# A change to a kernel

A Trainium2 kernel in Tile. Each change is traced through the code before it is run; then its result is given, and at the end why.

## The kernel

This version passes the check below.

~~~python
from contextlib import ExitStack
import concourse.bass as bass
import concourse.tile as tile
from concourse import mybir
from concourse._compat import with_exitstack
from concourse.masks import make_identity
F32 = mybir.dt.float32
F32R = mybir.dt.float32r
I32 = mybir.dt.int32
AF = mybir.ActivationFunctionType
ALU = mybir.AluOpType
AX = mybir.AxisListType
P = 128
EPS = 1e-5
@with_exitstack
def kernel_body(
    ctx: ExitStack,
    tc: tile.TileContext,
    x: bass.AP,
    Wq: bass.AP,
    Wk: bass.AP,
    Wv: bass.AP,
    Wg: bass.AP,
    Ws: bass.AP,
    Wo: bass.AP,
    g_norm: bass.AP,
    gate_w: bass.AP,
    up_w: bass.AP,
    down_w: bass.AP,
    gate_scale: bass.AP,
    up_scale: bass.AP,
    down_scale: bass.AP,
    out: bass.AP,
):
    nc = tc.nc
    B, T, D = x.shape
    DK = M = 64
    DV = 128
    H = Wq.shape[1] // DK
    FF = gate_w.shape[1]
    NT = T // P
    KC = D // P
    HG = 2
    NG = H // HG
    HM = HG * M
    HV = HG * DV
    NFC = FF // P
    QSCALE = DK ** -0.5
    const = ctx.enter_context(tc.tile_pool(name="const", bufs=1))
    resid = ctx.enter_context(tc.tile_pool(name="resid", bufs=1))
    wpool = ctx.enter_context(tc.tile_pool(name="wpool", bufs=2))
    one = ctx.enter_context(tc.tile_pool(name="one", bufs=1))
    two = ctx.enter_context(tc.tile_pool(name="two", bufs=2))
    dram = ctx.enter_context(tc.tile_pool(name="dram", bufs=1, space=bass.MemoryType.DRAM))
    ps = ctx.enter_context(tc.tile_pool(name="ps", bufs=2, space=bass.MemoryType.PSUM))
    ps1 = ctx.enter_context(tc.tile_pool(name="ps1", bufs=1, space=bass.MemoryType.PSUM))
    x1 = [resid.tile([P, NT, D], F32, tag=f"x1_{b}", name=f"x1_{b}") for b in range(B)]
    def load_x(b, split):
        src = x[b].rearrange("(n p) d -> p n d", p=P)
        if split:
            for n in range(NT):
                (nc.scalar if n % 2 else nc.sync).dma_start(x1[b][:, n, :], src[:, n, :])
        else:
            nc.sync.dma_start(x1[b], src)
    WCOLS = 3 * KC * HM + 2 * KC * HV + HG * D
    def cut(w, start, chunks, width):
        return w[:, start : start + chunks * width].rearrange("p (c n) -> p c n", c=chunks)
    def load_attn_weights(g):
        w = wpool.tile([P, WCOLS], F32, tag="w", name=f"wa_{g}")
        v, at = {}, 0
        for nm, src, width in (("s", Ws, HM), ("k", Wk, HM), ("q", Wq, HM), ("v", Wv, HV), ("g", Wg, HV)):
            v[nm] = cut(w, at, KC, width)
            at += KC * width
            nc.sync.dma_start(
                v[nm], src[:, g * width : (g + 1) * width].rearrange("(c p) n -> p c n", p=P)
            )
        v["o"] = cut(w, at, HG, D)
        nc.sync.dma_start(v["o"], Wo[g * HV : (g + 1) * HV, :].rearrange("(c p) n -> p c n", p=P))
        return v
    rounded = [
        dram.tile([P, 3, D], F32, tag=f"rounded_{c}", name=f"rounded_{c}") for c in range(NFC)
    ]
    CH = 3
    HOMES = (
        [("st", "kT", "qT"), ("e", "kn", "okT"), ("eT", "ok", "rzT")],
        [("v", "wT"), ("sg", "a0"), ("og", "a1")],
    )
    fw = {}
    def load_ffn_buffer(c0):
        w = wpool.tile([P, CH, 3, D], F32R, tag="w", name=f"wf_{c0}")
        for k in range(CH):
            nc.sync.dma_start(w[:, k].bitcast(F32), rounded[c0 + k])
            fw[c0 + k] = tuple(w[:, k, m, :] for m in range(3))
    def load_ffn_homes(c0, homes):
        for c, tags in enumerate(homes, c0):
            parts = []
            for tag in tags:
                n = 2 if len(tags) == 2 and not parts else 1
                m = len(parts)
                w = one.tile([P, n, D], F32R, tag=tag, name=f"wf_{c}_{m}")
                nc.sync.dma_start(w.bitcast(F32), rounded[c][:, m : m + n, :])
                parts += [w[:, i, :] for i in range(n)]
            fw[c] = tuple(parts)
    aw = {}
    load_x(0, True)
    aw[0] = load_attn_weights(0)
    for b in range(1, B):
        load_x(b, False)
    aw[1] = load_attn_weights(1)
    ident = const.tile([P, P], F32, tag="ident", name="ident")
    make_identity(nc, ident)
    tri = const.tile([P, P], F32, tag="tri", name="tri")
    nc.gpsimd.memset(tri, 1.0)
    nc.gpsimd.affine_select(
        out=tri,
        in_=tri,
        compare_op=ALU.is_ge,
        fill=0.0,
        base=0,
        pattern=[[1, P]],
        channel_multiplier=-1,
    )
    mhalf = const.tile([P, NT * HG], F32, tag="mhalf", name="mhalf")
    nc.gpsimd.memset(mhalf, -0.5)
    dsc = const.tile([P, D], F32, tag="dsc", name="dsc")
    NS = 2 * NFC + 1
    srow = const.tile([NS, P], F32, tag="srow", name="srow")
    scol = const.tile([P, NS], F32, tag="scol", name="scol")
    gwh = const.tile([P, 1], F32, tag="gwh", name="gwh")
    def load_scales():
        nc.gpsimd.dma_start(dsc, down_scale.partition_broadcast(P))
        nc.gpsimd.dma_start(srow[0:NFC, :], gate_scale.rearrange("(c p) -> c p", p=P))
        nc.gpsimd.dma_start(srow[NFC : 2 * NFC, :], up_scale.rearrange("(c p) -> c p", p=P))
        nc.gpsimd.dma_start(srow[2 * NFC : NS, :], g_norm.rearrange("(c p) -> c p", p=P))
    def scale_columns():
        pt = ps.tile([P, 512], F32, tag="tr", name="ps_scol")
        nc.tensor.transpose(pt[:, :NS], srow, ident[:NS, :NS])
        nc.vector.tensor_copy(scol, pt[:, :NS])
        nc.vector.tensor_scalar_mul(gwh, scol[:, 2 * NFC : NS], 0.5)
    xnT = [None] * B
    xlo = [None] * B
    def layernorm_T(b, which):
        src = x1[b]
        split = which == 2
        dst = resid.tile([P, KC, T], F32R if split else F32, tag=f"xnT_{b}", name=f"xnT{which}_{b}")
        low = resid.tile([P, KC, T], F32R, tag=f"xlo_{b}", name=f"xlo_{b}") if split else None
        stats = two.tile([P, NT, 6], F32, tag="stats", name=f"stats{which}_{b}")
        mv = two.tile([P, NT, 2], F32, tag="mv", name=f"mv{which}_{b}")
        rstd = two.tile([P, NT], F32, tag="rstd", name=f"rstd{which}_{b}")
        parts = [slice(n, n + 1) for n in range(NT)] if (b, which) == (0, 1) else [slice(0, NT)]
        def measure(part):
            for n in range(NT)[part]:
                nc.vector.bn_stats(stats[:, n, :], src[:, n, :])
                nc.vector.bn_aggr(mv[:, n, :], stats[:, n, :])
            nc.vector.tensor_scalar_add(rstd[:, part], mv[:, part, 1], EPS)
            nc.gpsimd.tensor_tensor(rstd[:, part], rstd[:, part], mhalf[:, part], ALU.pow)
        xn = {}
        def normalise(n):
            if n < len(parts):
                measure(parts[n])
            if 0 < n <= NT:
                n -= 1
                xn[n] = two.tile([P, D], F32, tag="xn", name=f"xn{which}_{b}_{n}")
                nc.vector.tensor_scalar(
                    xn[n], src[:, n, :], mv[:, n, 0:1], rstd[:, n : n + 1], ALU.subtract, ALU.mult
                )
        def step(n):
            pt = ps.tile([P, KC, P], F32, tag="tr", name=f"ps_xn{which}_{b}_{n}")
            for c in range(KC):
                nc.tensor.transpose(pt[:, c, :], xn[n][:, c * P : (c + 1) * P], ident)
            normalise(n + 3)
            cols = slice(n * P, (n + 1) * P)
            nc.scalar.copy(dst[:, :, cols], pt)
            if split:
                nc.vector.tensor_tensor(
                    low[:, :, cols], pt, dst[:, :, cols].bitcast(F32), ALU.subtract
                )
        for n in range(3):
            normalise(n)
        xnT[b], xlo[b] = dst, low
        return [lambda n=n: step(n) for n in range(NT)]
    steps = []
    def next_step():
        if steps:
            steps.pop(0)()
    def project_T(w, b, col0, name):
        pp = ps.tile([P, T], F32, tag="proj", name=name)
        for c in range(KC):
            nc.tensor.matmul(
                pp, w[:, c, col0 : col0 + P], xnT[b][:, c, :], start=(c == 0), stop=(c == KC - 1)
            )
        return pp
    def project_block(pp, w, b, half, r):
        n = 2 * half + r
        for c in range(KC):
            nc.tensor.matmul(
                pp[:, r, :],
                xnT[b][:, c, n * P : (n + 1) * P],
                w[:, c, :],
                start=(c == 0),
                stop=(c == KC - 1),
            )
    def transpose_4(src, name):
        pt = ps.tile([P, NT, P], F32, tag="tr", name=name)
        for n in range(NT):
            s = src[:, n, :] if len(src.shape) == 3 else src[:, n * P : (n + 1) * P]
            nc.tensor.transpose(pt[:, n, :], s, ident)
        return pt
    def diagonal_blocks(lT, rT, name):
        pa = [ps.tile([P, NT, P], F32, tag="att", name=f"ps_{name}_{h}") for h in range(HG)]
        for n in range(NT):
            cols = slice(n * P, (n + 1) * P)
            for h in range(HG):
                rows = slice(h * M, (h + 1) * M)
                nc.tensor.matmul(pa[h][:, n, :], lT[rows, cols], rT[rows, cols], start=True, stop=True)
        blocks = []
        for h in range(HG):
            a = one.tile([P, NT, P], F32, tag=f"a{h}", name=f"{name}_{h}")
            nc.vector.tensor_tensor(a, pa[h], tri.unsqueeze(1).to_broadcast([P, NT, P]), ALU.mult)
            blocks.append(a)
        return blocks
    def add_up(state, pt):
        nc.vector.tensor_copy(state[:, 0, :], pt[:, 0, :])
        for n in range(1, NT - 1):
            nc.vector.tensor_tensor(state[:, n, :], pt[:, n, :], state[:, n - 1, :], ALU.add)
    def states(left, right, width, name):
        pt = ps.tile([P, NT - 1, width], F32, tag="tr", name=name)
        for n in range(NT - 1):
            for h in range(HG):
                nc.tensor.matmul(
                    pt[h * M : (h + 1) * M, n, :],
                    left[:, n, h * M : (h + 1) * M],
                    right[:, n, h * width : (h + 1) * width],
                    start=True,
                    stop=True,
                )
        return pt
    NH = NT * HG
    LAST = f"{NG - 1}_{B - 1}"
    def attention_unit(g, b, before, beside):
        u = f"{g}_{b}"
        w = aw[g]
        pp = project_T(w["s"], b, 0, f"ps_s_{u}")
        st = one.tile([P, T], F32, tag="st", name=f"st_{u}")
        nc.vector.tensor_scalar(st, pp, 32.0, -32.0, ALU.min, ALU.max)
        eT = one.tile([P, T], F32, tag="eT", name=f"eT_{u}")
        nc.scalar.activation(eT, st, AF.Exp)
        pp = project_T(w["k"], b, 0, f"ps_k_{u}")
        kT = one.tile([P, T], F32, tag="kT", name=f"kT_{u}")
        nc.scalar.copy(kT, pp)
        rzT = one.tile([P, T], F32, tag="rzT", name=f"rzT_{u}")
        nc.vector.tensor_tensor_scan(rzT, eT, eT, 0.0, ALU.add, ALU.max)
        nc.vector.reciprocal(rzT, rzT)
        pp = project_T(w["q"], b, 0, f"ps_q_{u}")
        qT = one.tile([P, T], F32, tag="qT", name=f"qT_{u}")
        nc.scalar.mul(qT, pp, QSCALE)
        pt = transpose_4(eT, f"ps_e_{u}")
        e = one.tile([P, NT, HM], F32, tag="e", name=f"e_{u}")
        nc.vector.tensor_copy(e, pt)
        pt = transpose_4(kT, f"ps_kn_{u}")
        kn = one.tile([P, NT, HM], F32, tag="kn", name=f"kn_{u}")
        nc.scalar.copy(kn, pt)
        v = one.tile([P, NT, HV], F32, tag="v", name=f"v_{u}")
        pp = ps.tile([P, 2, HV], F32, tag="proj", name=f"ps_v_{u}_0")
        project_block(pp, w["v"], b, 0, 0)
        project_block(pp, w["v"], b, 0, 1)
        nc.scalar.copy(v[:, 0:2, :], pp)
        pt = states(kn, e, M, f"ps_sk_{u}")
        sk = one.tile([P, NT - 1, M], F32, tag="sk", name=f"sk_{u}")
        for work in beside:
            work()
        add_up(sk, pt)
        a = diagonal_blocks(kT, qT, f"a_{u}")
        pp = ps.tile([P, 2, HV], F32, tag="proj", name=f"ps_v_{u}_1")
        project_block(pp, w["v"], b, 1, 0)
        project_block(pp, w["v"], b, 1, 1)
        nc.scalar.copy(v[:, 2:4, :], pp)
        next_step()
        if before is not None:
            oT = one.tile([P, HG, T], F32, tag="oT", name=f"oT_{u}")
            transpose_output(oT, *before, 0)
        pok = ps1.tile([P, T], F32, tag="acc", name=f"ps_ok_{u}")
        for n in range(1, NT):
            cols = slice(n * P, (n + 1) * P)
            for h in range(HG):
                rows = slice(h * M, (h + 1) * M)
                nc.tensor.matmul(
                    pok[rows, cols], sk[rows, n - 1, :], qT[rows, cols], start=(n == 1), stop=False
                )
        for n in range(NT):
            for h in range(HG):
                rows = slice(h * M, (h + 1) * M)
                nc.tensor.matmul(
                    pok[rows, n * P : (n + 1) * P],
                    e[:, n, rows],
                    a[h][:, n, :],
                    start=False,
                    stop=(n == NT - 1),
                )
        okT = one.tile([P, T], F32, tag="okT", name=f"okT_{u}")
        nc.vector.tensor_tensor(okT, pok, rzT, ALU.mult)
        psv = states(e, v, DV, f"ps_sv_{u}")
        sv = one.tile([P, NT - 1, DV], F32, tag="sv", name=f"sv_{u}")
        add_up(sv, psv)
        next_step()
        sg = one.tile([P, NT, HV], F32, tag="sg", name=f"sg_{u}")
        def gate(half, pp):
            th = two.tile([P, 2, HV], F32, tag="ez", name=f"th_{u}_{half}")
            nc.scalar.activation(th, pp, AF.Tanh, scale=0.5)
            nc.vector.scalar_tensor_tensor(
                sg[:, 2 * half : 2 * half + 2, :], th, 1.0, pp, ALU.add, ALU.mult
            )
        pg = [ps.tile([P, 2, HV], F32, tag="proj", name=f"ps_g_{u}_{half}") for half in range(2)]
        project_block(pg[0], w["g"], b, 0, 0)
        pt = transpose_4(okT, f"ps_okn_{u}").rearrange("p n (h m) -> p (n h) m", m=M)
        mx = two.tile([P, NH], F32, tag="mx", name=f"mx_{u}")
        nc.vector.tensor_reduce(mx, pt, AX.X, ALU.max)
        ok = one.tile([P, NH, M], F32, tag="ok", name=f"ok_{u}")
        nc.vector.tensor_tensor(ok, pt, mx.unsqueeze(2).to_broadcast([P, NH, M]), ALU.subtract)
        nc.scalar.activation(ok, ok, AF.Exp)
        sm = two.tile([P, NH], F32, tag="sm", name=f"sm_{u}")
        nc.vector.tensor_reduce(sm, ok, AX.X, ALU.add)
        nc.vector.scalar_tensor_tensor(sm, sm, EPS, sm, ALU.mult, ALU.mult)
        project_block(pg[0], w["g"], b, 0, 1)
        gate(0, pg[0])
        if before is not None:
            transpose_output(oT, *before, 1)
        project_block(pg[1], w["g"], b, 1, 0)
        pt = transpose_4(ok.rearrange("p (n h) m -> p n (h m)", h=HG), f"ps_w_{u}")
        wT = one.tile([P, T], F32, tag="wT", name=f"wT_{u}")
        nc.vector.tensor_tensor(wT, pt.rearrange("p n t -> p (n t)"), rzT, ALU.mult)
        project_block(pg[1], w["g"], b, 1, 1)
        gate(1, pg[1])
        bb = diagonal_blocks(eT, wT, f"b_{u}")
        next_step()
        if before is not None:
            project_output(before[0], before[1], oT)
        else:
            next_step()
        po = ps1.tile([P, HG, NT, DV], F32, tag="acc", name=f"ps_ov_{u}")
        for n in range(1, NT):
            for h in range(HG):
                rows = slice(h * M, (h + 1) * M)
                nc.tensor.matmul(
                    po[:, h, n, :],
                    wT[rows, n * P : (n + 1) * P],
                    sv[rows, n - 1, :],
                    start=(n == 1),
                    stop=False,
                )
        for h in range(HG):
            for n in range(NT):
                nc.tensor.matmul(
                    po[:, h, n, :],
                    bb[h][:, n, :],
                    v[:, n, h * DV : (h + 1) * DV],
                    start=False,
                    stop=(n == NT - 1),
                )
        og = one.tile([P, HG, NT, DV], F32, tag="og", name=f"og_{u}")
        for h in range(HG):
            nc.scalar.activation(og[:, h], po[:, h], AF.Square)
        rs = two.tile([P, HG, NT], F32, tag="rs", name=f"rs_{u}")
        nc.vector.tensor_reduce(rs, og, AX.X, ALU.add)
        nc.vector.scalar_tensor_tensor(
            rs, rs, 1.0 / DV, sm.rearrange("p (n h) -> p h n", h=HG), ALU.mult, ALU.add
        )
        nc.gpsimd.tensor_tensor(rs, rs, mhalf.rearrange("p (h n) -> p h n", h=HG), ALU.pow)
        nc.vector.tensor_tensor(og, po, rs.unsqueeze(3).to_broadcast([P, HG, NT, DV]), ALU.mult)
        nc.gpsimd.tensor_tensor(og, og, sg.rearrange("p n (h v) -> p h n v", h=HG), ALU.mult)
        return g, b, og
    def transpose_output(oT, g, b, og, h):
        pt = transpose_4(og[:, h], f"ps_oT_{g}_{b}_{h}")
        nc.scalar.activation(oT[:, h, :], pt.rearrange("p n t -> p (n t)"), AF.Copy, scale=gwh)
    def project_output(g, b, oT):
        u = f"{g}_{b}"
        for n in range(NT):
            pp = ps.tile([P, D], F32, tag="proj", name=f"ps_o_{u}_{n}")
            for h in range(HG):
                nc.tensor.matmul(
                    pp,
                    oT[:, h, n * P : (n + 1) * P],
                    aw[g]["o"][:, h, :],
                    start=(h == 0),
                    stop=(h == HG - 1),
                )
            nc.vector.tensor_tensor(x1[b][:, n, :], x1[b][:, n, :], pp, ALU.add)
            if n == 1 and u != LAST:
                next_step()
        if b == B - 1:
            if g + 2 < NG:
                aw[g + 2] = load_attn_weights(g + 2)
            else:
                load_ffn_buffer((g + 2 - NG) * 2 * CH)
    QMAX = 464.0
    BIG = 3.0e38
    to_round = [(c, m) for c in range(NFC) for m in range(3)]
    staged = []
    def stage():
        if to_round:
            c, m = to_round.pop(0)
            cols = slice(c * P, (c + 1) * P)
            w = two.tile([P, D], F32, tag="qw", name=f"qw_{c}_{m}")
            if m < 2:
                src = (gate_w, up_w)[m][:, cols].rearrange("(c p) n -> p c n", p=P)
                nc.sync.dma_start(w.rearrange("p (c n) -> p c n", n=P), src)
            else:
                nc.sync.dma_start(w, down_w[cols, :])
            staged.append((c, m, w))
    def quantize():
        if not staged:
            return
        c, m, w = staged.pop(0)
        stage()
        a = one.tile([P, D], F32, tag="qa", name=f"qa_{c}_{m}")
        t = one.tile([P, D], F32, tag="qt", name=f"qt_{c}_{m}")
        nc.vector.tensor_scalar(t.bitcast(I32), w.bitcast(I32), 0x7FFFFFFF, None, ALU.bitwise_and)
        nc.vector.tensor_scalar(a.bitcast(I32), w.bitcast(I32), 0x7F800000, None, ALU.bitwise_and)
        nc.vector.tensor_scalar(t, t, QMAX, BIG, ALU.is_gt, ALU.mult)
        nc.vector.scalar_tensor_tensor(a, a, 2.0 ** -6, t, ALU.max, ALU.max)
        nc.vector.scalar_tensor_tensor(t, a, 1.5 * 2.0 ** 20, w, ALU.mult, ALU.add)
        q = one.tile([P, D], F32, tag="qq", name=f"qq_{c}_{m}")
        nc.vector.scalar_tensor_tensor(q, a, -1.5 * 2.0 ** 20, t, ALU.mult, ALU.add)
        nc.sync.dma_start(rounded[c][:, m, :], q)
    def project_split(w, b, name):
        pp = ps.tile([P, T], F32, tag="proj", name=name)
        for c in range(KC):
            for x in (xnT[b], xlo[b]):
                nc.tensor.matmul(
                    pp,
                    w[:, c * P : (c + 1) * P],
                    x[:, c, :],
                    start=(c == 0 and x is xnT[b]),
                    stop=(c == KC - 1 and x is xlo[b]),
                )
        return pp
    def ffn_hidden(b, c):
        u = f"{b}_{c}"
        gs = scol[:, c : c + 1]
        us = scol[:, NFC + c : NFC + c + 1]
        pg = project_split(fw[c][0], b, f"ps_fg_{u}")
        act = two.tile([P, T], F32, tag="ez", name=f"act_{u}")
        nc.scalar.activation(act, pg, AF.Silu, scale=gs)
        pu = project_split(fw[c][1], b, f"ps_fu_{u}")
        h = two.tile([P, T], F32, tag="h", name=f"h_{u}")
        nc.vector.scalar_tensor_tensor(h, pu, us, act, ALU.mult, ALU.mult)
        hi = two.tile([P, T], F32R, tag="qw", name=f"hi_{u}")
        nc.scalar.copy(hi, h)
        lo = one.tile([P, T], F32R, tag=("qa", "qt")[c % 2], name=f"lo_{u}")
        nc.vector.tensor_tensor(lo, h, hi.bitcast(F32), ALU.subtract)
        return hi, lo
    def ffn_down(b, c, parts, sums):
        def end(n):
            y = two.tile([P, D], F32, tag="xn", name=f"y_{b}_{n}")
            nc.vector.tensor_tensor(y, sums[n], dsc, ALU.mult)
            add = nc.vector if b == B - 1 and n % 2 else nc.gpsimd
            add.tensor_tensor(x1[b][:, n, :], x1[b][:, n, :], y, ALU.add)
            nc.sync.dma_start(out[b, n * P : (n + 1) * P, :], x1[b][:, n, :])
        for n in (2, 3, 0, 1):
            for k in range(2):
                nc.tensor.matmul(
                    sums[n],
                    parts[k][:, n * P : (n + 1) * P],
                    fw[c][2],
                    start=(c == 0 and k == 0),
                    stop=(c == NFC - 1 and k == 1),
                )
            if c == NFC - 1 and n > 1:
                end(n)
        if c == NFC - 1:
            for n in range(2):
                end(n)
    EVERY = {
        mybir.EngineType.PE,
        mybir.EngineType.DVE,
        mybir.EngineType.Activation,
        mybir.EngineType.Pool,
        mybir.EngineType.SP,
    }
    with tc.manual_schedule(engines=EVERY):
        for step in layernorm_T(0, 1):
            step()
        before = None
        for g in range(NG):
            for b in range(B):
                beside = []
                if g == 0 and b + 1 < B:
                    beside = [lambda: steps.extend(layernorm_T(b + 1, 1))]
                    if b == 0:
                        beside.append(load_scales)
                elif g == NG - 1 and b >= 2:
                    beside = [lambda: steps.extend(layernorm_T(b - 2, 2))]
                elif 0 < g < NG - 1:
                    beside = [quantize] * (2 if b % 2 else 1)
                if (g, b) == (0, B - 1):
                    beside = [stage]
                before = attention_unit(g, b, before, beside)
                if before[:2] == (0, 0):
                    scale_columns()
        assert not to_round and not staged
        prev = None
        for b in range(B):
            for c in range(NFC):
                h = ffn_hidden(b, c)
                if (b, c) == (0, 0):
                    load_ffn_homes(CH, HOMES[0])
                if (b, c) == (0, 1):
                    steps += layernorm_T(B - 2, 2)
                    oT = one.tile([P, HG, T], F32, tag="oT", name="oT_last")
                    for head in range(HG):
                        transpose_output(oT, *before, head)
                if (b, c) == (0, 2):
                    project_output(before[0], before[1], oT)
                    load_ffn_homes(3 * CH, HOMES[1])
                if (b, c) == (0, 6):
                    steps += layernorm_T(B - 1, 2)
                if prev is not None:
                    pb, pc, parts = prev
                    if pc == 0:
                        acc = ps1.tile([P, 2, D], F32, tag="acc", name=f"ps_fd_{pb}")
                        sums = [acc[:, n, :] for n in range(2)]
                        sums += [
                            ps.tile([P, D], F32, tag="att", name=f"ps_fe_{pb}_{n}") for n in range(2)
                        ]
                    ffn_down(pb, pc, parts, sums)
                if b == 0 and c > 1:
                    next_step()
                prev = (b, c, h)
        ffn_down(*prev, sums)
_INS = [
    "L0_attn_hidden_states",
    "L0_attn_Wq",
    "L0_attn_Wk",
    "L0_attn_Wv",
    "L0_attn_Wg",
    "L0_attn_Ws",
    "L0_attn_Wo",
    "L0_attn_g_norm_weight",
    "L0_ffn_gate_w",
    "L0_ffn_up_w",
    "L0_ffn_down_w",
    "L0_ffn_gate_scale",
    "L0_ffn_up_scale",
    "L0_ffn_down_scale",
]
_OUTS = [((4, 512, 512), "float32")]
def kernel(**inputs):
    import numpy as _np
    import concourse.bacc as _bacc
    import concourse.tile as _tile
    from concourse import mybir as _mybir
    from concourse.bass_utils import run_bass_kernel_spmd as _run
    nc = _bacc.Bacc("TRN2", target_bir_lowering=False, num_devices=1)
    arrays, args = {}, []
    for name in _INS:
        a = _np.ascontiguousarray(inputs[name])
        arrays[f"in_{name}_dram"] = a
        args.append(nc.dram_tensor(f"in_{name}_dram", a.shape, _mybir.dt.from_np(a.dtype), kind="ExternalInput").ap())
    for i, (shape, dtype) in enumerate(_OUTS):
        dt = _mybir.dt.from_np(_np.dtype(dtype))
        args.append(nc.dram_tensor(f"out_{i}_dram", shape, dt, kind="ExternalOutput").ap())
    with _tile.TileContext(nc) as tc:
        kernel_body(tc, *args)
    r = _run(nc, [arrays], core_ids=[0])
    got = tuple(r.results[0][f"out_{i}_dram"] for i in range(len(_OUTS)))
    return got[0]
~~~

## The check

Each version is built for the chip and then run in the instruction-level simulator with its race detector on. The run must end, and the outputs must be finite and agree with the reference within bounds. A version can fail by a data race, a semaphore race, a deadlock, NaN or inf, wrong values, a read of memory that it has not written, or a refusal by the build. The simulator fills memory that was never written with NaN and refuses most reads of bytes that still belong to an earlier tile. Tile gives a tile its slot at its first write; tiles of one tag take their slots in the order in which the code first writes them, while other ready work may be reordered; a deadlock over slots is found when the kernel is built.

## Change 1, to the kernel above

~~~diff
--- before.py
+++ after.py
@@ -83,7 +83,7 @@
     CH = 3
     HOMES = (
         [("st", "kT", "qT"), ("e", "kn", "okT"), ("eT", "ok", "rzT")],
-        [("v", "wT"), ("sg", "a0"), ("og", "a1")],
+        [("v", "wT"), ("oT", "a0"), ("og", "a1")],
     )
     fw = {}
     def load_ffn_buffer(c0):
@@ -183,9 +183,10 @@
     def next_step():
         if steps:
             steps.pop(0)()
-    def project_T(w, b, col0, name):
-        pp = ps.tile([P, T], F32, tag="proj", name=name)
-        for c in range(KC):
+    def project_T(w, b, col0, name, pp=None, chunks=None):
+        if pp is None:
+            pp = ps.tile([P, T], F32, tag="proj", name=name)
+        for c in chunks or range(KC):
             nc.tensor.matmul(
                 pp, w[:, c, col0 : col0 + P], xnT[b][:, c, :], start=(c == 0), stop=(c == KC - 1)
             )
@@ -303,15 +304,13 @@
         sv = one.tile([P, NT - 1, DV], F32, tag="sv", name=f"sv_{u}")
         add_up(sv, psv)
         next_step()
-        sg = one.tile([P, NT, HV], F32, tag="sg", name=f"sg_{u}")
-        def gate(half, pp):
-            th = two.tile([P, 2, HV], F32, tag="ez", name=f"th_{u}_{half}")
+        sg = []
+        def gate(h, pp):
+            th = two.tile([P, T], F32, tag="ez", name=f"th_{u}_{h}")
             nc.scalar.activation(th, pp, AF.Tanh, scale=0.5)
-            nc.vector.scalar_tensor_tensor(
-                sg[:, 2 * half : 2 * half + 2, :], th, 1.0, pp, ALU.add, ALU.mult
-            )
-        pg = [ps.tile([P, 2, HV], F32, tag="proj", name=f"ps_g_{u}_{half}") for half in range(2)]
-        project_block(pg[0], w["g"], b, 0, 0)
+            sg.append(one.tile([P, T], F32, tag=f"sg{h}", name=f"sg_{u}_{h}"))
+            nc.vector.scalar_tensor_tensor(sg[h], th, 1.0, pp, ALU.add, ALU.mult)
+        pg = project_T(w["g"], b, 0, f"ps_g_{u}_0", None, (0, 1))
         pt = transpose_4(okT, f"ps_okn_{u}").rearrange("p n (h m) -> p (n h) m", m=M)
         mx = two.tile([P, NH], F32, tag="mx", name=f"mx_{u}")
         nc.vector.tensor_reduce(mx, pt, AX.X, ALU.max)
@@ -321,16 +320,16 @@
         sm = two.tile([P, NH], F32, tag="sm", name=f"sm_{u}")
         nc.vector.tensor_reduce(sm, ok, AX.X, ALU.add)
         nc.vector.scalar_tensor_tensor(sm, sm, EPS, sm, ALU.mult, ALU.mult)
-        project_block(pg[0], w["g"], b, 0, 1)
-        gate(0, pg[0])
+        project_T(w["g"], b, 0, None, pg, (2, 3))
+        gate(0, pg)
         if before is not None:
             transpose_output(oT, *before, 1)
-        project_block(pg[1], w["g"], b, 1, 0)
+        pg = project_T(w["g"], b, DV, f"ps_g_{u}_1", None, (0, 1))
         pt = transpose_4(ok.rearrange("p (n h) m -> p n (h m)", h=HG), f"ps_w_{u}")
         wT = one.tile([P, T], F32, tag="wT", name=f"wT_{u}")
         nc.vector.tensor_tensor(wT, pt.rearrange("p n t -> p (n t)"), rzT, ALU.mult)
-        project_block(pg[1], w["g"], b, 1, 1)
-        gate(1, pg[1])
+        project_T(w["g"], b, DV, None, pg, (2, 3))
+        gate(1, pg)
         bb = diagonal_blocks(eT, wT, f"b_{u}")
         next_step()
         if before is not None:
@@ -367,11 +366,12 @@
         )
         nc.gpsimd.tensor_tensor(rs, rs, mhalf.rearrange("p (h n) -> p h n", h=HG), ALU.pow)
         nc.vector.tensor_tensor(og, po, rs.unsqueeze(3).to_broadcast([P, HG, NT, DV]), ALU.mult)
-        nc.gpsimd.tensor_tensor(og, og, sg.rearrange("p n (h v) -> p h n v", h=HG), ALU.mult)
-        return g, b, og
-    def transpose_output(oT, g, b, og, h):
+        return g, b, og, sg
+    def transpose_output(oT, g, b, og, sg, h):
         pt = transpose_4(og[:, h], f"ps_oT_{g}_{b}_{h}")
-        nc.scalar.activation(oT[:, h, :], pt.rearrange("p n t -> p (n t)"), AF.Copy, scale=gwh)
+        nc.vector.scalar_tensor_tensor(
+            oT[:, h, :], pt.rearrange("p n t -> p (n t)"), gwh, sg[h], ALU.mult, ALU.mult
+        )
     def project_output(g, b, oT):
         u = f"{g}_{b}"
         for n in range(NT):
@@ -434,6 +434,7 @@
                     stop=(c == KC - 1 and x is xlo[b]),
                 )
         return pp
+    KEPT = 3
     def ffn_hidden(b, c):
         u = f"{b}_{c}"
         gs = scol[:, c : c + 1]
@@ -444,30 +445,36 @@
         pu = project_split(fw[c][1], b, f"ps_fu_{u}")
         h = two.tile([P, T], F32, tag="h", name=f"h_{u}")
         nc.vector.scalar_tensor_tensor(h, pu, us, act, ALU.mult, ALU.mult)
-        hi = two.tile([P, T], F32R, tag="qw", name=f"hi_{u}")
+        if b == B - 1 and c >= NFC - KEPT:
+            both = resid.tile([P, 2, T], F32R, tag=f"xlo_{c - NFC + KEPT}", name=f"both_{u}")
+            hi, lo = both[:, 0, :], both[:, 1, :]
+        else:
+            hi = two.tile([P, T], F32R, tag="qw", name=f"hi_{u}")
+            lo = one.tile([P, T], F32R, tag=("qa", "qt")[c % 2], name=f"lo_{u}")
         nc.scalar.copy(hi, h)
-        lo = one.tile([P, T], F32R, tag=("qa", "qt")[c % 2], name=f"lo_{u}")
         nc.vector.tensor_tensor(lo, h, hi.bitcast(F32), ALU.subtract)
         return hi, lo
-    def ffn_down(b, c, parts, sums):
+    def ffn_down(b, chunks, sums):
         def end(n):
             y = two.tile([P, D], F32, tag="xn", name=f"y_{b}_{n}")
             nc.vector.tensor_tensor(y, sums[n], dsc, ALU.mult)
-            add = nc.vector if b == B - 1 and n % 2 else nc.gpsimd
+            add = nc.vector if b == B - 1 else nc.gpsimd
             add.tensor_tensor(x1[b][:, n, :], x1[b][:, n, :], y, ALU.add)
             nc.sync.dma_start(out[b, n * P : (n + 1) * P, :], x1[b][:, n, :])
+        last = chunks[-1][0] == NFC - 1
         for n in (2, 3, 0, 1):
-            for k in range(2):
-                nc.tensor.matmul(
-                    sums[n],
-                    parts[k][:, n * P : (n + 1) * P],
-                    fw[c][2],
-                    start=(c == 0 and k == 0),
-                    stop=(c == NFC - 1 and k == 1),
-                )
-            if c == NFC - 1 and n > 1:
+            for c, parts in chunks:
+                for k in range(2):
+                    nc.tensor.matmul(
+                        sums[n],
+                        parts[k][:, n * P : (n + 1) * P],
+                        fw[c][2],
+                        start=(c == 0 and k == 0),
+                        stop=(c == NFC - 1 and k == 1),
+                    )
+            if last and n > 1:
                 end(n)
-        if c == NFC - 1:
+        if last:
             for n in range(2):
                 end(n)
     EVERY = {
@@ -498,7 +505,7 @@
                 if before[:2] == (0, 0):
                     scale_columns()
         assert not to_round and not staged
-        prev = None
+        prev, kept = None, []
         for b in range(B):
             for c in range(NFC):
                 h = ffn_hidden(b, c)
@@ -512,7 +519,7 @@
                 if (b, c) == (0, 2):
                     project_output(before[0], before[1], oT)
                     load_ffn_homes(3 * CH, HOMES[1])
-                if (b, c) == (0, 6):
+                if (b, c) == (1, 1):
                     steps += layernorm_T(B - 1, 2)
                 if prev is not None:
                     pb, pc, parts = prev
@@ -522,11 +529,14 @@
                         sums += [
                             ps.tile([P, D], F32, tag="att", name=f"ps_fe_{pb}_{n}") for n in range(2)
                         ]
-                    ffn_down(pb, pc, parts, sums)
-                if b == 0 and c > 1:
+                    if pb == B - 1 and pc >= NFC - KEPT:
+                        kept.append((pc, parts))
+                    else:
+                        ffn_down(pb, [(pc, parts)], sums)
+                if c > 1:
                     next_step()
                 prev = (b, c, h)
-        ffn_down(*prev, sums)
+        ffn_down(B - 1, kept + [(c, h)], sums)
 _INS = [
     "L0_attn_hidden_states",
     "L0_attn_Wq",
~~~

### Trace

1. The diff, hunk by hunk.
   - `HOMES[1]`: chunk 10's home tag changes from `sg` to `oT`.
   - `project_T`: gains `pp` and `chunks`; PSUM tag `proj`.
   - Gate section: `sg` becomes a list of two [P,T] tiles, tags `sg0`/`sg1`; `gate` takes a head; the gate is projected transposed in two halves of the contraction.
   - Tail of `attention_unit`: the Pool multiply by `sg` goes, and `sg` is returned.
   - `transpose_output`: the ScalarE copy becomes a VectorE `scalar_tensor_tensor`.
   - `ffn_hidden`: for b=3 and the last three chunks, hi/lo go to `both`, tags `xlo_0..2`.
   - `ffn_down`: takes a list of chunks; the last batch adds on VectorE only.
   - Main loop: the last layernorm moves to (1,1), `next_step` runs for every b, and `kept` is introduced.

2. Sizes. B=4, T=D=512, KC=4, NT=4. `load_ffn_buffer` covers chunks 0-2 and 6-8, `HOMES[0]` covers 3-5, `HOMES[1]` covers 9-11, so NFC=12.

3. Does chunk 10 fit in `oT`? `n = 2 if len(tags) == 2 and not parts else 1` gives [P,2,512] of 4-byte elements, 4096 B. `oT` is [P,2,512] F32, also 4096 B. `a0` holds the third part, 2048 B in 2048 B.
   Who holds `oT` before? `oT_last` is written at (0,1) and read by `project_output` at (0,2), which stands above `load_ffn_homes(3 * CH, HOMES[1])`. For the slot, the DMA therefore waits only on earlier matmuls. First use of `fw[10]` is at (0,10).

4. `project_T` in halves. The first call gives `chunks=(0,1)`: c=0 has start True, c=1 neither flag. The second call has `pp=pg`, so no new tile; c=2 neither, c=3 stop. Between them stand `transpose_4(okT)` or `transpose_4(ok)` and `transpose_output`, all into tag `tr`. Could these clear the open group's bits? The Trainium skill's PSUM page says a first matmul clears written-bits over its own 2 KiB bank only, and `tr` and `proj` tiles are full separate banks. Count: tr 2 + proj 2 + att 2 + acc 2 = 8 banks, unchanged.
   The split order for head 0: `pg` opens, the softmax work is issued, `project_T(... pg, (2, 3))` closes, `gate(0, pg)` reads. Head 1 takes the other `proj` slot, last held by the second half of `v`, whose copy to `v[:, 2:4, :]` comes earlier. No cycle.

5. Are the values laid out alike? `w["g"]` is [P,4,256]; `w[:, c, col0 : col0 + P]` with col0 0 or 128 picks head 0 or 1. The output is [gate column, token]. `transpose_4(og[:, h])` turns [token, NT, DV] into [DV, NT, token], flattened to [DV, T]. Partition and free axes agree with `sg[h]`. The old formula was gwh·(og·sg) transposed; the new one is (ogT·gwh)·sgT, equal apart from rounding. `gwh` is [P,1] over DV and stays per partition.

6. Operands of the new instruction: in0 is PSUM, the scalar is an SBUF [P,1], in1 is SBUF, out is SBUF F32. Only one tensor input is from PSUM, as the PSUM page requires, and all start at partition 0. In `gate`, `th` is SBUF and `pp` PSUM, also one. `th` is 2048 B in tag `ez`, as before.

7. Is `gwh` written before its first read? `scale_columns()` follows unit (0,0); the first `transpose_output` is in unit (0,1). Yes.

8. Lifetime of `sg0`/`sg1` with one slot each. Unit u writes sg_u_0 and sg_u_1. In unit u+1 `transpose_output(oT, *before, 0)` reads sg_u_0 above `gate(0, pg)`, the next writer of `sg0`. `transpose_output(oT, *before, 1)` reads sg_u_1 after `gate(0, pg)` but above `gate(1, pg)`. Each release precedes the next write in code order, and every engine is under `manual_schedule`. The last unit's pair is read at (0,1), and no home now takes these tags. Had the two heads shared one tile, gate 0 would have waited on a later read; separate tags avoid that. Space is 2×2048 against the old 4096.

9. `og`: the removed Pool multiply was its last writer. Now the VectorE multiply by `rs` is; the transposes of the next unit depend on it. The next `og` write is the Square at the end of unit u+1, after both transposes.
   Unpacking `*before` gives g, b, og, sg, then h: it matches `transpose_output(oT, g, b, og, sg, h)`. `before[:2]` and `before[0], before[1]` still hold.

10. Layernorm moved. At (0,1) steps for b=2 are queued; `next_step` at c=2,3,4,5 empties the list. At (1,1) four for b=3; popped at (1,2)..(1,5). First read of `xnT[3]` and `xlo[3]` is at (3,0). Its source `x1[3]` is finished by `project_output` at (0,2) and only altered again by the last batch's `end`.
    Does `xn` (two slots) collide with `y`? Batch 0's four `y` tiles come at (1,0), in `ffn_down` of chunk 11; xn 0 and 1 are first written at (1,1), xn 2 after step 0's transposes, xn 3 after step 1's. The next `y` is at (2,0). In order.

11. `both` tiles. At (3,9) tag `xlo_0`, (3,10) `xlo_1`, (3,11) `xlo_2`. Size [P,2,512]×4 = 4096 B in an 8192 B slot ([P,4,512]). Former holders `xlo[0..2]` are last read in `ffn_hidden(0..2, 11)`, all earlier. `xlo_3`, still being read by batch 3, is untouched. `hi = both[:, 0, :]` is written by the ScalarE copy before `lo` reads it; `.bitcast(F32)` on a slice is already used on `dst[:, :, cols]`. Sliced `parts[k][:, n * P ...]` is [P,128], as before.

12. `kept`. At (3,9) prev is (3,8), handled normally. At (3,10) chunk 9 is appended, at (3,11) chunk 10. The final call passes 9, 10 and (c,h)=(11, hidden). Each n runs 9, 10, 11; stop falls at c=11, k=1; no chunk is lost or doubled. For b<3, `last` is true only for chunk 11. Accumulators: n=2,3 in `att`, n=0,1 one bank each of `acc`; no start flag occurs between. `end(2)` reads its own bank while the array writes n=3's.

13. VectorE adds in the last batch: y and x1 stay tracked tiles, and the output DMA waits on the add. Batch 3's `x1` blocks have no other writer then.

14. Forecast. No fault was followed to a failure. The riskiest new access is the held-over `sg` read in the following unit; it is closed by `transpose_output(oT, *before, 1)` standing above `gate(1, pg)`. The reuse of `xlo_0..2` is closed by those low tiles having their last read in earlier batches. The version is expected to pass.

Verdict before the run: it passes the check (chance of passing: 91 in 100).

### Result

The version passed the check. It also gave the right result on a Trainium2 chip.

## Why change 1 passed

A near version deadlocked:

~~~text
DeadlockException: Deadlock detected!
Tile ps_fe_1_0_8469 (needed by I-8471, InstMatmult from kernel.py::468) is waiting for a slot of tag 'att' of pool 'ps' (bufs=2); all of that tag's slots are held by ps_fe_0_0_7959, ps_fe_0_1_7960.
Tile y_0_2_8420 (needed by I-8421, InstTensorTensor from kernel.py::460) is waiting for a slot of tag 'xn' of pool 'two' (bufs=2); all of that tag's slots are held by xn2_3_0_8414, xn2_3_1_8416.
If the tiles on a line above must be live at the same time, raise bufs= for their tag or give some of them another tag.
  line 572, in kernel: with _tile.TileContext(nc) as tc:
~~~

From that version to this one:

~~~diff
--- before.py
+++ after.py
@@ -520,5 +520,5 @@
                     project_output(before[0], before[1], oT)
                     load_ffn_homes(3 * CH, HOMES[1])
-                if (b, c) == (1, 0):
+                if (b, c) == (1, 1):
                     steps += layernorm_T(B - 1, 2)
                 if prev is not None:
~~~

One place easy to break was the moved layernorm, because it shares the two slots of tag `xn` with the `y` tiles of `ffn_down`. `layernorm_T` writes `xn[0]` and `xn[1]` at once, through `normalise(n)` for n up to 2. Only the transposes in `step(0)` and `step(1)` release them, and `if c > 1: next_step()` first issues these at (1,2). Batch 0's four `y` tiles are written in `ffn_down` at (1,0).

With `if (b, c) == (1, 1):` they are written and read before the two `xn` tiles, and the next `y` comes at (2,0).

The near version has (1,0), where the layernorm stands above that `ffn_down`. The message shows the result: `y_0_2` waits on `xn`, held by `xn2_3_0` and `xn2_3_1`. The multiply that writes `y_0_2` is also the reader of `ps_fe_0_0`, and it cannot run, so `ps_fe_1_0`, first written at (1,1), waits on `att`. The transposes that would free `xn` come behind that matmul in the TensorE order under `manual_schedule`, which closes the cycle. The last link is read from the code; the message names the two waits and their holders. In the kernel before change 1, (0,6) with steps at c = 6 to 9 protected this. A chip run of change 1 passed as well.

The trace in hindsight. The forecast was right. Step 10 decided it: it counted the two `xn` slots, placed batch 0's `y` tiles at (1,0), the first `xn` writes at (1,1) and the steps at (1,2) to (1,5). Recounted, these hold.

One detail of step 4 is false: `transpose_output` does not stand between the two halves of a gate group. It comes after `gate(0, pg)` and before head 1's first `project_T`, so only `transpose_4(okT)` or `transpose_4(ok)` falls inside an open group. The argument from separate banks holds all the same.

Step 14 ranks the held-over `sg` read as riskiest, while the near version's run shows the `xn` order to be an edge that one changed line breaks. The result settles the doubts about `sg0`/`sg1` reuse, the split gate groups and the `xlo_0` to `xlo_2` reuse for these inputs. Step 2 infers NFC=12 from the home and buffer lists, as `gate_w` shapes are not printed.

To carry over. When a stage that fills all slots of a tag is moved in a manually scheduled loop, list the other users of that tag. Check that they come before the stage, or after the instructions that release its slots, in each engine's issue order.
